# A change to a kernel

A Trainium2 kernel in raw Bass. Each change is traced through the code before it is run; then its result is given, and at the end why.

## The inputs

From the reference program:

~~~python
kernel_name = 'mk_metaformer_d1_conv_nhwc512_r4_04e763'
~~~

The reference program's inputs, by name, type and shape:

~~~text
x: float32 [4, 32, 49, 128]
L0_conv_Wq: float32 [128, 128]
L0_conv_Wk: float32 [128, 128]
L0_conv_Wv: float32 [128, 128]
L0_conv_Wp: float32 [128, 128]
L0_conv_bp: float32 [128]
L0_conv_wq: float32 []
L0_conv_wk: float32 []
L0_conv_wv: float32 []
L0_conv_wa: float32 []
L0_conv_wp: float32 []
L0_ffn_Wg: float32 [128, 8]
L0_ffn_W1: float32 [8, 128, 512]
L0_ffn_b1: float32 [8, 512]
L0_ffn_W2: float32 [8, 512, 128]
L0_ffn_b2: float32 [8, 128]
~~~

## The kernel

This version passes the check below. Parts that the changes do not touch are left out, as marked.

~~~python
from contextlib import ExitStack
import concourse.bass as bass
from concourse import mybir
ALU = mybir.AluOpType
ACT = mybir.ActivationFunctionType
# ... lines 6 to 11 stand in the diff
        self.engine, self.semaphore, self.base, self.count = engine, semaphore, 0, 0
    def mark(self, instruction):
        instruction.then_inc(self.semaphore, 1)
        self.count += 1
        return self.count
    def wait(self, mark):
        self.engine.wait_ge(self.semaphore, self.base + mark)
def metaformer_block(nc, x, Wq, Wk, Wv, Wp, bp, lif_w, Wg, W1, b1, W2, b2, out):
    T, B, N, C = x.shape
    TB = T * B
    E, _, HID = W1.shape
    HB = HID // 128
    HEADS = 8
    D = C // HEADS
    NPAD = 64
    PAIRS = TB // 2
    LN1_EPS, LN2_EPS, GATE_EPS = 1e-6, 1e-5, 1e-6
    TOK = TB * N
    TILES = TOK // 128
    R = 7
    G = TILES // R
    SB = 8
    BLOCKS = TB // SB
    BC = SB * N
    LAG = 7
    SLOTS = BLOCKS + LAG
    assert C == 128 and TB == 128 and HID % 128 == 0 and TOK % (128 * R) == 0 and N <= NPAD and BC <= 512
# ... lines 39 to 44 stand in the diff
        return W * g // BC
    def norm2_block(g):
# ... lines 47 to 53 stand in the diff
            if (norm1_slot[g] + 1 if norm1_slot[g] > -1 else -1) == slot:
                got += [("turn", 0, g, c) for c in range(2)]
        if slot + 1 < BLOCKS:
# ... lines 57 to 65 stand in the diff
                + [(1, g) for g in range(G) if norm2_slot[g] == slot])
    norm_order = [x for s in range(-1, END) for x in norms(s)]
    norm_rank = {x: i for i, x in enumerate(norm_order)}
    item_rank, ring = {}, {}
    for s in range(-1, END):
        ring[s] = ring_items(s)
        for it in ring[s]:
            item_rank[it] = len(item_rank)
    ctx = ExitStack()
    with ctx:
        def sb(name, shape, dt=F32):
            return ctx.enter_context(nc.sbuf_tensor(name, shape, dt))
        def sem(name):
            return ctx.enter_context(nc.semaphore(name))
        PS = ctx.enter_context(nc.psum_tensor("PS", [128, 8, 512], F32))
        RING, KVT_BANK, KV_BANK, Y_BANK, PERM_BANK = 0, 2, 3, 5, 7
        X = sb("X", [128, TILES, C])
        XD = sb("XD", [128, R, C])
        XN = sb("XN", [128, R, C])
        xT = sb("xT", [128, TOK])
        spikes = [sb(f"spikes{i}", [128, 3, SB, NPAD], BF16) for i in range(2)]
        H = [sb(f"H{i}", [128, SB, 4, N]) for i in range(3)]
# ... lines 88 to 91 left out
        KV = [sb(f"KV{i}", [128, 4, 2, 128], BF16) for i in range(2)]
        Y = sb("Y", [128, C, PAIRS], F16)
        HY = sb("HY", [128, N, B])
        VY = sb("VY", [128, N, B])
        ysp = [sb(f"ysp{i}", [128, B, N], BF16) for i in range(2)]
        osp = sb("osp", [128, TOK], BF16)
        shift = sb("shift", [128, 2, 304], F16)
        mask = sb("mask", [128, HEADS, D])
        identf = sb("identf", [128, 128])
        identb = sb("identb", [128, 128], BF16)
        ones = HY[:].rearrange("p n b -> p (n b)")[:, 0:608].rearrange("p (a b) -> p a b", a=2)
# ... lines 103 to 112 left out
        ln = sb("ln", [128, 2, 6, TILES])
        Wg_s = sb("Wg_s", [128, E])
        W1_s = sb("W1_s", [128, E, HID])
        W2_s = sb("W2_s", [128, E, HB, C])
# ... lines 117 to 131 stand in the diff
        ffn_in = sem("ffn_in")
        consts = sem("consts")
        dve = sem("dve_step")
# ... lines 135 to 144 left out
        xn_ready = sem("xn_ready")
        xt_turned = sem("xt_turned")
        ring_done = sem("ring_done")
        ring_copied = sem("ring_copied")
# ... lines 149 to 154 left out
        y_copied = sem("y_copied")
# ... lines 156 to 160 left out
        osp_turned = sem("osp_turned")
        res_added = sem("res_added")
# ... lines 163 to 173 stand in the diff
        PERM = [(n, min(n + 14, N)) for n in range(0, N, 14)]
        @block.sync
        def _(sp):
            for g in range(G):
                sp.dma_start(X[:, R * g:R * g + R, :], x_v[:, R * g:R * g + R, :]).then_inc(x_in[g], 16)
            sp.dma_start(W1_s[:], W1.rearrange("e c h -> c e h")).then_inc(ffn_in, 16)
            sp.dma_start(W2_s[:], W2.rearrange("e (b h) c -> h e b c", h=128)).then_inc(ffn_in, 16)
            sp.dma_start(b1r[:], b1.rearrange("e (b h) -> (e b) h", h=128)).then_inc(ffn_in, 16)
            sp.dma_start(b2b[:], b2.rearrange("e c -> (e c)").partition_broadcast(128)
                         .rearrange("p (e c) -> p e c", c=C)).then_inc(ffn_in, 16)
# ... lines 184 to 189 stand in the diff
            sp.wait_ge(stored, 16 * G)
        @block.gpsimd
        def _(pool):
            steps = Steps(pool, pools)
# ... lines 194 to 196 left out
            pool.memset(Y[:], 0.0).then_inc(consts, 1)
            steps.wait(3)
            one = ones[:, 0, 0:128]
            pool.affine_select(out=identf[:], in_=one, compare_op=ALU.is_equal, fill=0.0, base=0,
                               pattern=[[-1, 128]], channel_multiplier=1).then_inc(consts, 1)
            pool.affine_select(out=identb[:], in_=one, compare_op=ALU.is_equal, fill=0.0, base=0,
                               pattern=[[-1, 128]], channel_multiplier=1).then_inc(consts, 1)
            pool.affine_select(out=shift[:], in_=ones, compare_op=ALU.is_equal, fill=0.0, base=127,
                               pattern=[[-64, 2], [-1, 304]], channel_multiplier=1).then_inc(pools, 1)
            steps.count += 1
            steps.wait(steps.count)
            pool.memset(shift[64:128, 0, :], 0.0).then_inc(consts, 1)
            pool.memset(shift[0:64, 1, :], 0.0).then_inc(consts, 1)
            pool.wait_ge(consts, 5)
            m1 = pool.affine_select(out=mask[:], in_=ones[:, 0, 0:128].rearrange("p (h d) -> p h d", d=D),
                                    compare_op=ALU.is_ge, fill=0.0, base=0,
                                    pattern=[[-D, HEADS], [0, D]], channel_multiplier=1)
            m = steps.mark(m1)
            steps.wait(m)
            pool.affine_select(out=mask[:], in_=mask[:], compare_op=ALU.is_ge, fill=0.0, base=D - 1,
# ... lines 217 to 223 stand in the diff
                if k:
# ... lines 225 to 234 stand in the diff
                for i, w in enumerate((Wq, Wk, Wv, Wp)):
                    act.dma_start(wrow[:, i, :], w).then_inc(w_in, 16)
                act.dma_start(lw[:], lif_w.partition_broadcast(128)).then_inc(w_in, 16)
                act.dma_start(bp_c[:], bp.rearrange("(c a) -> c a", a=1)).then_inc(w_in, 16)
                act.dma_start(Wg_s[:], Wg).then_inc(w_in, 16)
            act.wait_ge(w_in, 16 * 7)
            nc.scalar.activation(sg[:], lw[:], ACT.Exp, scale=-1.0).then_inc(lw_exp, 1)
            act.wait_ge(w_turned, 1)
            nc.scalar.activation(wT[:].rearrange("p a c -> p (a c)"), PS[:, 0, :], ACT.Copy).then_inc(w_ready, 1)
            act.wait_ge(sg_ready, 1)
            def spread(phase, g):
                act.wait_ge(var_ready, norm_rank[phase, g] + 1)
                cols = slice(R * g, R * g + R)
                nc.scalar.activation(ln[:, phase, 4, cols], ln[:, phase, 3, cols], ACT.Sqrt,
                                     bias=(lneps1, lneps2)[phase][:], scale=1.0 / C).then_inc(std_ready, 1)
            def copy_item(item):
# ... lines 251 to 254 left out
                if kind == "turn":
                    k0, k1 = (R * b + x for x in CUTS[c])
                    nc.scalar.activation(xT[:, 128 * k0:128 * k1], bank[:, 0:128 * (k1 - k0)],
                                         ACT.Copy).then_inc(ring_copied, 1)
# ... lines 259 to 263 left out
                src = bank[:, 0:BC].rearrange("p (s n) -> p s n", n=N)
                if w == 3:
                    nc.scalar.activation(dst, src, ACT.Identity, scale=sg[:, 4:5],
                                         bias=bsg[:, 0:1]).then_inc(ring_copied, 1)
                else:
                    nc.scalar.activation(dst, src, ACT.Copy, scale=sg[:, w:w + 1]).then_inc(ring_copied, 1)
            def copy_kvt(i):
# ... lines 271 to 273 left out
                nc.scalar.activation(KVT[i % 2][:].rearrange("p w a c -> p (w a c)"), PS[:, KVT_BANK, :].bitcast(BF16),
                                     ACT.Copy).then_inc(kvt_copied, 1)
            def copy_y(i):
                for half in range(2):
                    act.wait_ge(y_done, 2 * i + half + 1)
                    for par in range(2):
                        rows = slice(64 * par, 64 * par + N)
                        src = PS[rows, Y_BANK + half, :].rearrange("p (i h c) -> p i h c", i=2, h=2)[:, :, par, :]
                        p0 = 4 * i + 2 * half
                        nc.scalar.activation(Y[rows, :, p0:p0 + 2].rearrange("p c i -> p i c"), src,
                                             ACT.Copy, scale=D ** -0.5).then_inc(y_copied, 1)
            def copy_perm(t):
                if t:
                    act.wait_ge(hy_used, t)
                for c, (n0, n1) in enumerate(PERM):
                    act.wait_ge(perm_done, len(PERM) * t + c + 1)
                    k = n1 - n0
# ... lines 291 to 296 stand in the diff
                        spread(*x_)
                for it in ring[slot]:
                    copy_item(it)
# ... lines 300 to 302 left out
                    if slot % BT == 0:
                        copy_perm(slot // BT - 1)
# ... lines 305 to 325 stand in the diff
            do = steps.mark
            do(v.memset(lneps1[:], LN1_EPS))
            do(v.memset(lneps2[:], LN2_EPS))
            def chain(ins):
                steps.wait(do(ins))
# ... lines 331 to 335 left out
            v.tensor_tensor(bsg[:], bp_c[:], sg[:, 4:5], ALU.mult).then_inc(sg_ready, 1)
            def norm_stats(phase, g):
                for k in range(R * g, R * g + R):
                    last = do(v.bn_stats(stats[:, k, :], X[:, k, :]))
                steps.wait(last)
# ... lines 341 to 348 left out
                v.scalar_tensor_tensor(l[:, 3, :], l[:, 1, :], C / 4.0, l[:, 2, :], ALU.mult,
                                       ALU.add).then_inc(var_ready, 1)
            def norm_spread(phase, g):
                l = ln[:, phase, :, R * g:R * g + R]
                v.wait_ge(std_ready, norm_rank[phase, g] + 1)
                v.reciprocal(l[:, 5, :], l[:, 4, :]).then_inc(rstd_ready, 1)
            def add_residual(g):
                v.wait_ge(osp_turned, g + 1)
                rows = X[:, R * g:R * g + R, :].rearrange("p n c -> p (n c)")
                v.wait_ge(xn_ready, norm_rank[0, g] + 1)
                v.tensor_tensor(rows, PS[:, PERM_BANK, :].bitcast(BF16)[:, 0:W], rows,
                                ALU.add).then_inc(res_added, 1)
# ... lines 361 to 363 left out
            chain(v.tensor_copy(wpT[:, 0, :], WpT))
            chain(v.tensor_tensor(wres[:, 0, :], WpT, wpT[:, 0, :], ALU.subtract))
# ... lines 366 to 371 stand in the diff
            steps.wait(steps.count)
            for w, col in enumerate((0, 1, 2, 4)):
                do(v.tensor_scalar(OM[:, w, :], OM[:, w, :], osg[:, col:col + 1], None, ALU.mult))
            v.memset(VY[:], 0.0).then_inc(wp_split, 1)
            steps.wait(steps.count)
            def mask_kv(i):
# ... lines 378 to 380 left out
                src = PS[:, KV_BANK:KV_BANK + 2, :].rearrange("p h (i c) -> p h i c", i=4)
                dst = KV[i % 2][:].rearrange("p i h c -> p h i c")
                mb = mask[:].rearrange("p h d -> p (h d)").unsqueeze(1).to_broadcast([128, 8, 128])
                mb = mb.rearrange("p (h i) c -> p h i c", h=2)
                v.tensor_tensor(dst, src, mb, ALU.mult).then_inc(kv_masked, 1)
            def y_lif(t):
                v.wait_ge(perm_copied, len(PERM) * (t + 1))
                if t >= 2:
                    v.wait_ge(ring_done, item_rank["qkv", 3, BT * (t - 1) - 1, 0] + 1)
                flat = lambda a: a[:].rearrange("p n b -> p (n b)")
                chain(v.scalar_tensor_tensor(flat(HY), flat(VY), osg[:, 3:4], flat(HY), ALU.mult, ALU.add))
                v.tensor_scalar(ysp[t % 2][:].rearrange("p b n -> p n b"), HY[:], 1.0, None,
# ... lines 393 to 399 stand in the diff
                    hi = 4 if slot >= LAG else 3
                    h, cur = H[slot % 3], slice(lo, hi)
                    last = ("qkv", 3, slot - LAG, 0) if slot >= LAG else ("qkv", 2, slot, 0)
                    v.wait_ge(ring_copied, item_rank[last] + 1)
                    for st in range(SB):
# ... lines 405 to 409 left out
                        steps.wait(m)
                        m = do(v.scalar_tensor_tensor(flat(VV[:, cur, :]), flat(h[:, st, cur, :]), 1.0,
                                                      flat(h[:, st, cur, :]), ALU.is_lt, ALU.mult))
                        steps.wait(m)
# ... lines 414 to 417 left out
                        steps.wait(m)
# ... lines 419 to 425 left out
                    if slot >= LAG:
# ... lines 427 to 430 left out
                        if slot >= BLOCKS:
                            v.wait_ge(osp_ready, ob + 1)
                            v.sem_inc(block_done, 1)
                for phase, g in norms(slot):
                    if phase == 0:
                        v.wait_ge(x_ready, g + 1)
                    else:
                        add_residual(g)
# ... lines 439 to 492 stand in the diff
            pe.wait_ge(w_in, 16 * 7)
            for i in range(4):
                m = pe.transpose(PS[:, 0, i * 128:i * 128 + 128], wrow[:, i, :], identf[:])
            m.then_inc(w_turned, 1)
            pe.wait_ge(w_ready, 1)
            def ring_item(item):
                kind, w, b, c = item
                n = item_rank[item]
                bank = PS[:, RING + n % 2, :]
                if n >= 2:
# ... lines 503 to 511 stand in the diff
                        pe.sem_inc(xt_turned, 1)
                elif w < 3:
                    g = (BC * (b + 1) - 1) // W
                    pe.wait_ge(ring_copied, item_rank["turn", 0, g, 1] + 1)
                    pe.matmul(bank[:, 0:BC], wT[:, w, :], xT[:, BC * b:BC * b + BC], start=True,
                              stop=True).then_inc(ring_done, 1)
                else:
                    t = b // BT
                    pe.wait_ge(ysp_ready, t + 1)
                    src = ysp[t % 2][:, SB * (b % BT):SB * (b % BT) + SB, :].rearrange("p b n -> p (b n)")
# ... lines 522 to 524 left out
            def pair(w, p):
                p *= 2
                return spikes[p // SB % 2][:, w, p % SB:p % SB + 2, :].rearrange("p h n -> p (h n)")
# ... lines 528 to 537 left out
            def key_value(i):
# ... lines 539 to 541 left out
                for a in range(4):
                    for par in range(2):
                        rows = slice(64 * par, 64 * par + N)
                        m = pe.matmul(PS[:, KV_BANK + par, a * 128:a * 128 + 128], KVT[i % 2][rows, 0, a, :],
                                      KVT[i % 2][rows, 1, a, :], start=True, stop=True)
                m.then_inc(kv_done, 1)
            def query(i):
                pe.wait_ge(kv_masked, i + 1)
                for half in range(2):
                    if i:
                        pe.wait_ge(y_copied, 4 * (i - 1) + 2 * half + 2)
                    for a in range(2):
                        m = pe.matmul(PS[:, Y_BANK + half, a * 256:a * 256 + 256], pair(0, 4 * i + 2 * half + a),
                                      KV[i % 2][:, 2 * half + a, :, :].rearrange("p h c -> p (h c)"), start=True,
                                      stop=True)
                    m.then_inc(y_done, 1)
            perm_bank_users = [0, 0]
            def permute(t):
                pe.wait_ge(y_copied, 4 * BT * (t + 1))
# ... lines 561 to 577 left out
            def turn_out(g):
# ... lines 579 to 583 left out
                perm_bank_users[1] += 1
                for r in range(R):
                    k = R * g + r
# ... lines 587 to 592 stand in the diff
                    if phase:
                        turn_out(g)
                for it in ring[slot]:
                    ring_item(it)
                if 1 <= slot <= BLOCKS:
                    turn_kv(slot - 1)
                    key_value(slot - 1)
# ... lines 600 to 635 stand in the diff
    import numpy as np
    import concourse.bacc as bacc
# ... lines 638 to 651 left out
~~~

## The check

Each version is built for the chip and then run in the instruction-level simulator with its race detector on. The run must end, and the outputs must be finite and agree with the reference within bounds. A version can fail by a data race, a semaphore race, a deadlock, NaN or inf, wrong values, a read of memory that it has not written, or a refusal by the build. The simulator fills memory that was never written with NaN and refuses most reads of bytes that still belong to an earlier tile. The race detector takes semaphore waits and drains, with what follows from them, as order. Queue order serves between TensorE's matmuls and transposes, except in the row-tile case below; on another engine it does not order a compute instruction's write after an earlier compute instruction's read, whatever the distance. It also counts as data races, when nothing orders them, two engines on one PSUM bank and 32-partition quadrant, reads included; two matmuls from different row tiles of one tiling mode into one bank and quadrant; and two Pool instructions in which different Q7 cores both read or both write the same 16 partitions, the cores being counted from each operand's start partition. A wait on an engine's compute instruction covers its earlier compute instructions. Most reads of SBUF or PSUM bytes last written under another tensor's name are refused, padding included.

## Change 1, to the kernel above

~~~diff
--- before.py
+++ after.py
@@ -6,6 +6,7 @@
 AX = mybir.AxisListType
 F32 = mybir.dt.float32
 BF16 = mybir.dt.bfloat16
+I32 = mybir.dt.int32
 F16 = mybir.dt.float16
 class Steps:
     def __init__(self, engine, semaphore):
@@ -39,6 +40,16 @@
     W = R * 128
     CUTS = [(0, 4), (4, R)]
     BT = BLOCKS // T
+    ROWS = 256
+    HALVES = ROWS // 128
+    CAP = TOK + ROWS
+    PIECES = 2 * TOK // ROWS + E - 1
+    PIECES += PIECES % 2
+    PAYLOAD = C + 2
+    SKIPPED = 2.0 ** 20
+    COUNTS = -(-TOK // ROWS)
+    assert 2 * TOK % ROWS == 0
+    AHEAD = 2
     x_v = x.rearrange("t b n c -> (t b n) c").rearrange("(k p) c -> p k c", p=128)
     out_v = out.rearrange("t b n c -> (t b n) c").rearrange("(k p) c -> p k c", p=128)
     def norm1_block(g):
@@ -47,7 +58,9 @@
         return (W * (g + 1) - 1) // BC
     norm1_slot = {g: norm1_block(g) - 3 for g in range(G)}
     norm2_slot = {g: norm2_block(g) + LAG + 1 for g in range(G)}
-    END = max(norm2_slot.values()) + 2
+    END = max(norm2_slot.values()) + 4
+    def gate_group(slot, behind):
+        return [g for g in range(G) if norm2_slot[g] + behind == slot]
     def ring_items(slot):
         got = []
         for g in range(G):
@@ -57,9 +70,8 @@
             got += [("qkv", w, slot + 1, 0) for w in range(3)]
         if 0 <= slot + 1 - LAG < BLOCKS:
             got.append(("qkv", 3, slot + 1 - LAG, 0))
-        for g in range(G):
-            if norm2_slot[g] + 1 == slot:
-                got += [("turn", 1, g, c) for c in range(2)]
+        for g in gate_group(slot, 1):
+            got += [("turn", 1, g, c) for c in range(2)]
         return got
     def norms(slot):
         return ([(0, g) for g in range(G) if max(norm1_slot[g], -1) == slot]
@@ -117,15 +129,48 @@
         b1r = sb("b1r", [E * HB, 128])
         b1c = sb("b1c", [128, E * HB])
         b2b = sb("b2b", [128, E, C])
-        g1 = sb("g1", [128, 6, TILES])
         rank = sb("rank", [128, E])
-        score = sb("score", [128, TILES, E])
+        score = sb("score", [128, TILES, 2])
+        XG = [sb(f"XG{i}", [128, R, PAYLOAD]) for i in range(2)]
+        pad_rows = sb("pad_rows", [128, HALVES, PAYLOAD])
+        twice_token = sb("twice_token", [128, TILES])
+        gate = sb("gate", [128, 7, R, E])
+        gate1 = sb("gate1", [128, 6, R])
+        chosen = sb("chosen", [128, R + 1, E], BF16)
+        before = sb("before", [128, 128], BF16)
+        all_ones = sb("all_ones", [128, 128], BF16)
+        filled = sb("filled", [128, E])
+        place = [sb(f"place{i}", [128, 2, R], I32) for i in range(2)]
+        upto = sb("upto", [128, E, E])
+        region = sb("region", [128, E])
+        counts_at = sb("counts_at", [128, COUNTS])
+        piece_no = sb("piece_no", [128, PIECES])
+        tally = sb("tally", [128, E, COUNTS])
+        passed = sb("passed", [128, 2, PIECES, E])
+        count1 = sb("count1", [128, 5, E])
+        piece_rank = sb("piece_rank", [128, PIECES])
+        piece_f = sb("piece_f", [128, 2, PIECES])
+        piece_expert = sb("piece_expert", [128, PIECES], I32)
+        piece_start = sb("piece_start", [128, PIECES], I32)
+        region_end = sb("region_end", [128, E], I32)
+        rows_in = [sb(f"rows_in{i}", [128, HALVES, PAYLOAD]) for i in range(2)]
+        rows_T = [sb(f"rows_T{i}", [128, ROWS]) for i in range(2)]
+        rows_out = [sb(f"rows_out{i}", [128, HALVES, C]) for i in range(2)]
+        target = [sb(f"target{i}", [128, HALVES], I32) for i in range(2)]
+        b1_now = [sb(f"b1_now{i}", [128, HB]) for i in range(2)]
         lneps1 = sb("lneps1", [128, 1])
         lneps2 = sb("lneps2", [128, 1])
         free = Y[:].rearrange("p c n -> p (c n)").bitcast(F32)
-        hid = [free[:, i * HB * 512:(i + 1) * HB * 512].rearrange("p (b c) -> p b c", b=HB) for i in range(2)]
-        gt = osp[:].bitcast(F32)[:, 0:6 * TILES * E].rearrange("p (k n e) -> p k n e", k=6, e=E)
-        XD2 = H[0][:].rearrange("p s w n -> p (s w n)")[:, 0:1024].rearrange("p (k a c) -> p k a c", k=2, c=C)
+        hid = [free[:, i * HB * ROWS:(i + 1) * HB * ROWS].rearrange("p (b c) -> p b c", b=HB) for i in range(2)]
+        w_now = [free[:, (2 + i) * HB * ROWS:(3 + i) * HB * ROWS].rearrange("p (l c) -> p l c", l=2)
+                 for i in range(2)]
+        shares = ([xT[:, i * 2 * W:(i + 1) * 2 * W] for i in range(3)]
+                  + [W1_s[:].rearrange("p e h -> p (e h)")[:, i * 2 * W:(i + 1) * 2 * W] for i in range(2)]
+                  + [W2_s[:].rearrange("p e b c -> p (e b c)")[:, i * 2 * W:(i + 1) * 2 * W] for i in range(2)])
+        shares = [a.rearrange("p (n k c) -> p n k c", k=2, c=C) for a in shares]
+        by_expert = nc.dram_tensor("by_expert", (E * CAP + ROWS, PAYLOAD), F32, kind="Internal").ap()
+        by_token = nc.dram_tensor("by_token", (2 * TOK, C), F32, kind="Internal").ap()
+        by_token_v = by_token.rearrange("(n p k) c -> p n k c", p=128, k=2)
         x_in = [sem(f"x_in{g}") for g in range(G)]
         x_ready = sem("x_ready")
         w_in = sem("w_in")
@@ -163,11 +208,26 @@
         logits_done = sem("logits_done")
         gate_in = sem("gate_in")
         gate_exp = sem("gate_exp")
-        score_ready = sem("score_ready")
+        logits_used = sem("logits_used")
+        chosen_ready = sem("chosen_ready")
+        ranked = sem("ranked")
+        place_ready = sem("place_ready")
+        scattered = [sem(f"scattered{i}") for i in range(2)]
+        pieces_ready = sem("pieces_ready")
+        padded = sem("padded")
+        piece_in = [sem(f"piece_in{i}") for i in range(2)]
+        piece_read = sem("piece_read")
+        piece_turned = sem("piece_turned")
+        piece_copied = sem("piece_copied")
+        w1_set = sem("w1_set")
+        w2_set = sem("w2_set")
+        b1_set = sem("b1_set")
         up_done = sem("up_done")
         gelu_done = sem("gelu_done")
         down_done = sem("down_done")
-        y_added = sem("y_added")
+        rows_ready = sem("rows_ready")
+        rows_sent = [sem(f"rows_sent{i}") for i in range(2)]
+        shares_in = [sem(f"shares_in{g}") for g in range(G)]
         out_ready = sem("out_ready")
         stored = sem("stored")
         block = ctx.enter_context(nc.Block())
@@ -184,6 +244,28 @@
             for g in range(G):
                 sp.wait_ge(x_in[g], 16)
                 sp.sem_inc(x_ready, 1)
+            sp.wait_ge(pieces_ready, 1)
+            pad_src = pad_rows[:]
+            for e in range(E):
+                end = sp.value_load(region_end[0:1, e:e + 1], min_val=e * CAP, max_val=e * CAP + TOK)
+                sp.dma_start(by_expert[bass.ds(end, ROWS), :].rearrange("(p a) c -> p a c", a=HALVES),
+                             pad_src).then_inc(padded, 16)
+            sp.dma_start(by_expert[E * CAP:E * CAP + ROWS, :].rearrange("(p a) c -> p a c", a=HALVES),
+                         pad_src).then_inc(padded, 16)
+            sp.wait_ge(padded, 16 * (E + 1))
+            for i in range(2):
+                sp.wait_ge(scattered[i], 16 * 2 * R * ((G + 1 - i) // 2))
+            with sp.Fori(0, PIECES // 2) as i:
+                for b in range(2):
+                    start = sp.value_load(piece_start[0:1, bass.ds(2 * i + b, 1)], min_val=0, max_val=E * CAP)
+                    sp.wait_ge(piece_read, 2 * i + b + 1)
+                    sp.dma_start(rows_in[b][:], by_expert[bass.ds(start, ROWS), :]
+                                 .rearrange("(p a) c -> p a c", a=HALVES)).then_inc(piece_in[b], 16)
+            for b in range(2):
+                sp.wait_ge(rows_sent[b], 16 * HALVES * (PIECES // 2))
+            sp.wait_ge(down_done, PIECES + AHEAD)
+            for g in range(G):
+                sp.dma_start(shares[g], by_token_v[:, R * g:R * g + R]).then_inc(shares_in[g], 16)
             for g in range(G):
                 sp.wait_ge(out_ready, g + 1)
                 sp.dma_start(out_v[:, R * g:R * g + R, :], X[:, R * g:R * g + R, :]).then_inc(stored, 16)
@@ -217,7 +299,22 @@
                                pattern=[[D, HEADS], [0, D]], channel_multiplier=-1).then_inc(consts, 1)
             pool.iota(rank[:], pattern=[[-1, E]], base=E, channel_multiplier=0,
                       allow_small_or_imprecise_dtypes=True).then_inc(consts, 1)
-            for k, (phase, g) in enumerate(norm_order):
+            pool.memset(all_ones[:], 1.0).then_inc(consts, 1)
+            pool.affine_select(out=before[:], in_=one, compare_op=ALU.is_ge, fill=0.0, base=-1,
+                               pattern=[[1, 128]], channel_multiplier=-1).then_inc(consts, 1)
+            pool.affine_select(out=upto[:], in_=ones[:, 0, 0:E * E].rearrange("p (e f) -> p e f", f=E),
+                               compare_op=ALU.is_ge, fill=0.0, base=0, pattern=[[1, E], [-1, E]],
+                               channel_multiplier=0).then_inc(consts, 1)
+            for table, pattern, channel in ((twice_token, [[256, TILES]], 2), (region, [[CAP, E]], 0),
+                                            (counts_at, [[ROWS, COUNTS]], 0), (piece_no, [[1, PIECES]], 0)):
+                pool.iota(table[:], pattern=pattern, base=0, channel_multiplier=channel,
+                          allow_small_or_imprecise_dtypes=True).then_inc(consts, 1)
+            pool.memset(chosen[:], 0.0).then_inc(consts, 1)
+            m = steps.mark(pool.memset(pad_rows[:], 0.0))
+            steps.wait(m)
+            pool.memset(pad_rows[:, :, C:C + 1], SKIPPED).then_inc(consts, 1)
+            def normalise(phase, g):
+                k = norm_rank[phase, g]
                 rows = X[:, R * g:R * g + R, :]
                 bc = lambda row: ln[:, phase, row, R * g:R * g + R].unsqueeze(2).to_broadcast([128, R, C])
                 pool.wait_ge(rstd_ready, k + 1)
@@ -225,10 +322,39 @@
                     pool.wait_ge(xn_ready, k)
                 m = steps.mark(pool.tensor_tensor(XD[:], rows, bc(0), ALU.subtract))
                 steps.wait(m)
-                if k:
-                    pool.wait_ge(xt_turned, k)
-                pool.tensor_tensor(XN[:], XD[:], bc(5), ALU.mult).then_inc(xn_ready, 1)
-        NCONST = 7
+                if phase == 0:
+                    if g:
+                        pool.wait_ge(xt_turned, max(norm_rank[0, g - 1] + 1, 1))
+                    dst = XN[:]
+                else:
+                    if g >= 2:
+                        pool.wait_ge(scattered[g % 2], 16 * 2 * R * (g // 2))
+                        pool.wait_ge(xt_turned, norm_rank[1, g - 2] + 1)
+                    m = steps.mark(pool.tensor_copy(XG[g % 2][:, :, C], twice_token[:, R * g:R * g + R]))
+                    steps.wait(m)
+                    dst = XG[g % 2][:, :, 0:C]
+                pool.tensor_tensor(dst, XD[:], bc(5), ALU.mult).then_inc(xn_ready, 1)
+            def scatter(g):
+                pool.wait_ge(place_ready, 2 * g + 2)
+                pool.wait_ge(xn_ready, norm_rank[1, g] + 1)
+                for r in range(R):
+                    for k in range(2):
+                        pool.indirect_dma_start(by_expert, bass.IndirectOffsetOnAxis(
+                            ap=place[g % 2][:, k, r:r + 1], axis=0), XG[g % 2][:, r, :], None).then_inc(scattered[g % 2], 16)
+            for slot in range(-1, END):
+                for x_ in norms(slot):
+                    normalise(*x_)
+                for g in gate_group(slot, 3):
+                    scatter(g)
+            with pool.Fori(0, PIECES // 2) as i:
+                for b in range(2):
+                    pool.wait_ge(piece_read, AHEAD + 2 * i + b + 1)
+                    pool.wait_ge(rows_ready, AHEAD + 2 * i + b + 1)
+                    for a in range(HALVES):
+                        pool.indirect_dma_start(by_token, bass.IndirectOffsetOnAxis(
+                            ap=target[b][:, a:a + 1], axis=0), rows_out[b][:, a, :], None,
+                            bounds_check=2 * TOK - 1, oob_is_err=False).then_inc(rows_sent[b], 16)
+        NCONST = 16
         @block.scalar
         def _(act):
             with nc.allow_non_contiguous_dma(reason="a column of biases"):
@@ -291,6 +417,10 @@
                     src = PS[:, PERM_BANK, 0:k * B].rearrange("p (n h j) -> p n h j", n=k, h=2)
                     dst = HY[:, n0:n1, :].rearrange("p n (j h) -> p n h j", h=2)
                     nc.scalar.activation(dst, src, ACT.Copy, scale=sg[:, 3:4]).then_inc(perm_copied, 1)
+            def gate_exponents(g):
+                act.wait_ge(gate_in, g + 1)
+                nc.scalar.activation(gate[:, 1], gate[:, 0], ACT.Exp).then_inc(gate_exp, 1)
+                nc.scalar.activation(gate1[:, 2], gate1[:, 1], ACT.Exp).then_inc(gate_exp, 1)
             for slot in range(-1, END):
                 if slot < 0:
                     for x_ in norms(slot):
@@ -305,21 +435,27 @@
                 if slot >= 0:
                     for x_ in norms(slot):
                         spread(*x_)
-            act.wait_ge(gate_in, 1)
-            nc.scalar.activation(gt[:, 1], gt[:, 0], ACT.Exp).then_inc(gate_exp, 1)
-            k = 0
-            for g in range(G):
-                for c0, c1 in CUTS:
-                    for e in range(E):
-                        for hb in range(HB):
-                            act.wait_ge(up_done, k + 1)
-                            if k >= 2 * HB:
-                                act.wait_ge(down_done, k // HB - 1)
-                            cols = slice(0, 128 * (c1 - c0))
-                            nc.scalar.activation(hid[(k // HB) % 2][:, hb, cols], PS[:, hb, cols],
-                                                 ACT.Gelu, bias=b1c[:, e * HB + hb:e * HB + hb + 1]
-                                                 ).then_inc(gelu_done, 1)
-                            k += 1
+                for g in gate_group(slot, 2):
+                    gate_exponents(g)
+            def copy_turned(j, b):
+                act.wait_ge(piece_turned, j + 1)
+                act.wait_ge(up_done, HB * (j + 1))
+                nc.scalar.activation(rows_T[b][:], PS[:, 6 + b, 0:ROWS], ACT.Copy).then_inc(piece_copied, 1)
+            def gelu(j, b):
+                act.wait_ge(down_done, j + 1)
+                act.wait_ge(b1_set, j + 1)
+                for hb in range(HB):
+                    act.wait_ge(up_done, HB * (j + AHEAD) + hb + 1)
+                    nc.scalar.activation(hid[b][:, hb, :], PS[:, hb, b * ROWS:b * ROWS + ROWS], ACT.Gelu,
+                                         bias=b1_now[b][:, hb:hb + 1]).then_inc(gelu_done, 1)
+            copy_turned(0, 0)
+            with act.Fori(0, PIECES // 2 - 1) as i:
+                for b in range(2):
+                    copy_turned(2 * i + b + 1, 1 - b)
+                    gelu(2 * i + b, b)
+            copy_turned(PIECES - 1, 1)
+            gelu(PIECES - 2, 0)
+            gelu(PIECES - 1, 1)
         @block.vector
         def _(v):
             steps = Steps(v, dve)
@@ -366,6 +502,8 @@
             chain(v.tensor_copy(wpT[:, 1, :], wres[:, 0, :]))
             chain(v.tensor_tensor(wres[:, 1, :], wres[:, 0, :], wpT[:, 1, :], ALU.subtract))
             m = do(v.tensor_copy(wpT[:, 2, :], wres[:, 1, :]))
+            v.sem_inc(piece_read, AHEAD)
+            v.sem_inc(rows_ready, AHEAD)
             steps.wait(m)
             do(v.memset(OM[:], 1.0))
             do(v.memset(U[:], 0.0))
@@ -393,7 +531,59 @@
                                 ALU.is_ge).then_inc(ysp_ready, 1)
                 v.scalar_tensor_tensor(flat(VY), flat(HY), 1.0, flat(HY), ALU.is_lt, ALU.mult).then_inc(hy_used, 1)
                 v.wait_ge(hy_used, t + 1)
+            small = PS[:, PERM_BANK, 448:512].rearrange("p (r e) -> p r e", e=E)
+            lg = small[:, 0:R, :]
+            rk = rank[:].unsqueeze(1).to_broadcast([128, R, E])
+            bc = lambda a: a.unsqueeze(2).to_broadcast([128, R, E])
+            def choose(g):
+                d, ex, t, hit1, d2, hit2 = (gate[:, k] for k in range(6))
+                top, top2, e2, r1, r2, _ = (gate1[:, k] for k in range(6))
+                v.wait_ge(logits_done, g + 1)
+                chain(v.tensor_reduce(top, lg, AX.X, ALU.max))
+                chain(v.tensor_tensor(d, lg, bc(top), ALU.subtract))
+                chain(v.scalar_tensor_tensor(t, d, 0.0, rk, ALU.is_ge, ALU.mult))
+                chain(v.tensor_reduce(r1, t, AX.X, ALU.max))
+                if g >= 2:
+                    v.wait_ge(scattered[g % 2], 16 * 2 * R * (g // 2))
+                do(v.tensor_copy(XG[g % 2][:, :, C + 1], r1))
+                chain(v.tensor_tensor(hit1, t, bc(r1), ALU.is_equal))
+                chain(v.scalar_tensor_tensor(d2, hit1, -1e30, d, ALU.mult, ALU.add))
+                v.tensor_reduce(top2, d2, AX.X, ALU.max).then_inc(gate_in, 1)
+                v.wait_ge(gate_in, g + 1)
+                chain(v.tensor_tensor(t, d2, bc(top2), ALU.is_equal))
+                chain(v.tensor_tensor(t, t, rk, ALU.mult))
+                chain(v.tensor_reduce(r2, t, AX.X, ALU.max))
+                chain(v.tensor_tensor(hit2, t, bc(r2), ALU.is_equal))
+                v.tensor_tensor(chosen[:, 0:R, :], hit1, hit2, ALU.add).then_inc(chosen_ready, 1)
+            def rank_rows(g):
+                d, ex, t, hit1, d2, hit2, t2 = (gate[:, k] for k in range(7))
+                top, top2, e2, r1, r2, den = (gate1[:, k] for k in range(6))
+                share = score[:, R * g:R * g + R, :]
+                v.wait_ge(gate_exp, 2 * g + 2)
+                a = do(v.tensor_reduce(den, ex, AX.X, ALU.add))
+                v.wait_ge(ranked, g + 1)
+                b = do(v.tensor_tensor(t, small[:, 0:R, :], filled[:].unsqueeze(1).to_broadcast([128, R, E]),
+                                       ALU.add))
+                steps.wait(a)
+                a = do(v.scalar_tensor_tensor(den, den, GATE_EPS, e2, ALU.mult, ALU.add))
+                steps.wait(b)
+                do(v.tensor_tensor(filled[:], small[:, R, :], filled[:], ALU.add))
+                b = do(v.tensor_tensor(d2, t, hit1, ALU.mult))
+                c = do(v.tensor_tensor(t2, t, hit2, ALU.mult))
+                steps.wait(a)
+                a = do(v.tensor_scalar(den, den, 1.0, None, ALU.add))
+                if g >= 2:
+                    v.wait_ge(scattered[g % 2], 16 * 2 * R * (g // 2))
+                steps.wait(b)
+                with nc.allow_low_precision(reason="whole numbers below 2 ** 24"):
+                    v.tensor_reduce(place[g % 2][:, 0, :], d2, AX.X, ALU.add).then_inc(place_ready, 1)
+                    steps.wait(c)
+                    v.tensor_reduce(place[g % 2][:, 1, :], t2, AX.X, ALU.add).then_inc(place_ready, 1)
+                steps.wait(a)
+                chain(v.reciprocal(share[:, :, 0], den))
+                chain(v.tensor_tensor(share[:, :, 1], e2, share[:, :, 0], ALU.mult))
             v.wait_ge(consts, NCONST)
+            chain(v.tensor_copy(filled[:], region[:]))
             for slot in range(-1, END):
                 if 0 <= slot < SLOTS:
                     lo = 0 if slot < BLOCKS else 3
@@ -439,54 +629,83 @@
                     norm_stats(phase, g)
                 for x_ in norms(slot):
                     norm_spread(*x_)
-            bc = lambda a: a.unsqueeze(2).to_broadcast([128, TILES, E])
-            v.wait_ge(logits_done, 1)
-            lg = PS[:, 0, 0:TILES * E].rearrange("p (n e) -> p n e", e=E)
-            rk = rank[:].unsqueeze(1).to_broadcast([128, TILES, E])
-            chain(v.tensor_reduce(g1[:, 0, :], lg, AX.X, ALU.max))
-            v.tensor_tensor(gt[:, 0], lg, bc(g1[:, 0, :]), ALU.subtract).then_inc(gate_in, 1)
-            v.wait_ge(gate_exp, 1)
-            ex = gt[:, 1]
-            chain(v.tensor_reduce(g1[:, 1, :], ex, AX.X, ALU.add))
-            def first_largest(src, m, hit):
-                chain(v.tensor_reduce(m, src, AX.X, ALU.max))
-                chain(v.tensor_tensor(gt[:, 2], src, bc(m), ALU.is_equal))
-                chain(v.tensor_tensor(gt[:, 2], gt[:, 2], rk, ALU.mult))
-                chain(v.tensor_reduce(g1[:, 5, :], gt[:, 2], AX.X, ALU.max))
-                chain(v.tensor_tensor(hit, gt[:, 2], bc(g1[:, 5, :]), ALU.is_equal))
-            first_largest(ex, g1[:, 2, :], gt[:, 3])
-            chain(v.scalar_tensor_tensor(gt[:, 4], gt[:, 3], -2.0, ex, ALU.mult, ALU.add))
-            first_largest(gt[:, 4], g1[:, 3, :], gt[:, 5])
-            chain(v.tensor_tensor(g1[:, 2, :], g1[:, 2, :], g1[:, 3, :], ALU.add))
-            chain(v.scalar_tensor_tensor(g1[:, 2, :], g1[:, 1, :], GATE_EPS, g1[:, 2, :], ALU.mult, ALU.add))
-            chain(v.reciprocal(g1[:, 4, :], g1[:, 2, :]))
-            chain(v.tensor_tensor(gt[:, 3], gt[:, 3], gt[:, 5], ALU.add))
-            chain(v.tensor_tensor(gt[:, 4], gt[:, 3], ex, ALU.mult))
-            chain(v.tensor_tensor(score[:], gt[:, 4], bc(g1[:, 4, :]), ALU.mult))
+                for g in gate_group(slot, 3):
+                    rank_rows(g)
+                for g in gate_group(slot, 2):
+                    choose(g)
+            spread_to = lambda a, n: a.unsqueeze(1).to_broadcast([128, n, E])
+            chain(v.tensor_tensor(count1[:, 0], filled[:], region[:], ALU.subtract))
+            chain(v.tensor_tensor(tally[:], counts_at[:].unsqueeze(1).to_broadcast([128, E, COUNTS]),
+                                  count1[:, 0].unsqueeze(2).to_broadcast([128, E, COUNTS]), ALU.is_lt))
+            chain(v.tensor_reduce(count1[:, 1], tally[:], AX.X, ALU.add))
+            chain(v.tensor_tensor(tally[:, :, 0:E], upto[:], spread_to(count1[:, 1], E), ALU.mult))
+            chain(v.tensor_reduce(count1[:, 2], tally[:, :, 0:E], AX.X, ALU.add))
+            chain(v.tensor_scalar(count1[:, 3], count1[:, 1], -float(ROWS), float(CAP), ALU.mult, ALU.add))
+            chain(v.tensor_tensor(passed[:, 0], piece_no[:].unsqueeze(2).to_broadcast([128, PIECES, E]),
+                                  spread_to(count1[:, 2], PIECES), ALU.is_ge))
+            chain(v.tensor_reduce(piece_f[:, 0], passed[:, 0], AX.X, ALU.add))
+            chain(v.tensor_scalar(piece_f[:, 0], piece_f[:, 0], E - 1.0, None, ALU.min))
+            chain(v.tensor_scalar(piece_rank[:], piece_f[:, 0], -1.0, float(E), ALU.mult, ALU.add))
+            chain(v.tensor_copy(piece_expert[:], piece_f[:, 0]))
+            chain(v.tensor_tensor(passed[:, 1], passed[:, 0], spread_to(count1[:, 3], PIECES), ALU.mult))
+            chain(v.tensor_reduce(piece_f[:, 1], passed[:, 1], AX.X, ALU.add))
+            chain(v.scalar_tensor_tensor(piece_f[:, 1], piece_no[:], float(ROWS), piece_f[:, 1], ALU.mult, ALU.add))
+            chain(v.tensor_scalar(piece_start[:], piece_f[:, 1], float(E * CAP), None, ALU.min))
+            chain(v.tensor_copy(region_end[:], filled[:]))
             v.wait_ge(ffn_in, 16 * 4)
             v.wait_ge(w_turned, 2)
-            v.tensor_copy(b1c[:], PS[:, 1, 0:E * HB]).then_inc(score_ready, 1)
-            v.wait_ge(xn_ready, 2 * G)
-            k = 0
+            v.tensor_copy(b1c[:], PS[:, 1, 0:E * HB]).then_inc(pieces_ready, 1)
+            v.wait_ge(pieces_ready, 1)
+            def expert_of(j):
+                return v.value_load(piece_expert[0:1, bass.ds(j, 1)], min_val=0, max_val=E - 1)
+            def set_w1(j, b, e):
+                v.wait_ge(up_done, HB * (j + 1))
+                v.tensor_copy(w_now[b][:, 0, :], W1_s[:].rearrange("p e h -> p (e h)")[:, bass.ds(e * HID, HID)]
+                              ).then_inc(w1_set, 1)
+            def set_w2(j, b, e):
+                v.wait_ge(down_done, j + 1)
+                v.tensor_copy(b1_now[b][:], b1c[:, bass.ds(e * HB, HB)]).then_inc(b1_set, 1)
+                v.tensor_copy(w_now[b][:, 1, :],
+                              W2_s[:].rearrange("p e b c -> p (e b c)")[:, bass.ds(e * HB * C, HB * C)]
+                              ).then_inc(w2_set, 1)
+            def set_target(j, b, i):
+                v.wait_ge(piece_turned, j + 1)
+                v.wait_ge(rows_sent[b], 16 * HALVES * i)
+                v.scalar_tensor_tensor(target[b][:], rows_in[b][:, :, C + 1], piece_rank[:, bass.ds(j, 1)],
+                                       rows_in[b][:, :, C], ALU.not_equal, ALU.add).then_inc(piece_read, 1)
+            def add_b2(j, b, i):
+                e = expert_of(j)
+                v.wait_ge(down_done, AHEAD + j + 1)
+                v.wait_ge(rows_sent[b], 16 * HALVES * i)
+                b2_e = b2b[:].rearrange("p e c -> p (e c)")[:, bass.ds(e * C, C)]
+                v.tensor_tensor(rows_out[b][:], PS[:, 4 + b, 0:ROWS].rearrange("p (a c) -> p a c", a=HALVES),
+                                b2_e.unsqueeze(1).to_broadcast([128, HALVES, C]), ALU.add).then_inc(rows_ready, 1)
+            for j in range(2):
+                e = expert_of(j)
+                set_w1(j, j, e)
+                set_w2(j, j, e)
+                set_target(j, j, 0)
+            with v.Fori(0, PIECES // 2 - 1) as i:
+                for b in range(2):
+                    e = expert_of(2 * i + b + 2)
+                    set_w1(2 * i + b + 2, b, e)
+                    add_b2(2 * i + b, b, i)
+                    set_w2(2 * i + b + 2, b, e)
+                    set_target(2 * i + b + 2, b, i + 1)
+            for b in range(2):
+                add_b2(PIECES - 2 + b, b, PIECES // 2 - 1)
             for g in range(G):
-                for c0, c1 in CUTS:
-                    for e in range(E):
-                        v.wait_ge(down_done, k + 1)
-                        for c in range(c1 - c0):
-                            n = R * g + c0 + c
-                            sc = score[:, n, e:e + 1]
-                            m = do(v.scalar_tensor_tensor(XD2[:, k % 2, c, :], b2b[:, e, :], sc, X[:, n, :],
-                                                          ALU.mult, ALU.add))
-                        steps.wait(m)
-                        for c in range(c1 - c0):
-                            n = R * g + c0 + c
-                            sc = score[:, n, e:e + 1]
-                            m = do(v.scalar_tensor_tensor(X[:, n, :], PS[:, 4 + k % 2, c * 128:c * 128 + 128], sc,
-                                                          XD2[:, k % 2, c, :], ALU.mult, ALU.add))
-                        steps.wait(m)
-                        v.sem_inc(y_added, 1)
-                        k += 1
-                v.sem_inc(out_ready, 1)
+                v.wait_ge(shares_in[g], 16)
+                for k in range(2):
+                    for r in range(R):
+                        n = R * g + r
+                        m = v.scalar_tensor_tensor(X[:, n, :], shares[g][:, r, k, :], score[:, n, k:k + 1], X[:, n, :],
+                                                   ALU.mult, ALU.add)
+                        if k == 0:
+                            do(m)
+                    if k == 0:
+                        steps.wait(steps.count)
+                m.then_inc(out_ready, 1)
         @block.tensor
         def _(pe):
             pe.wait_ge(consts, NCONST)
@@ -503,9 +722,10 @@
                     pe.wait_ge(ring_copied, n - 1)
                 if kind == "turn":
                     k0, k1 = CUTS[c]
+                    src = XG[b % 2] if w else XN
                     pe.wait_ge(xn_ready, norm_rank[w, b] + 1)
                     for r in range(k0, k1):
-                        m = pe.transpose(bank[:, (r - k0) * 128:(r - k0) * 128 + 128], XN[:, r, :], identf[:])
+                        m = pe.transpose(bank[:, (r - k0) * 128:(r - k0) * 128 + 128], src[:, r, 0:C], identf[:])
                     m.then_inc(ring_done, 1)
                     if c:
                         pe.wait_ge(ring_done, n + 1)
@@ -587,6 +807,24 @@
                     m = pe.transpose(PS[:, PERM_BANK, :].bitcast(BF16)[:, r * 128:r * 128 + 128],
                                      osp[:, k * 128:k * 128 + 128], identb[:])
                 m.then_inc(osp_turned, 1)
+            small = PS[:, PERM_BANK, 448:512].rearrange("p (r e) -> p r e", e=E)
+            def logits(g):
+                pe.wait_ge(ring_copied, item_rank["turn", 1, g, 1] + 1)
+                if g:
+                    pe.wait_ge(place_ready, 2 * g)
+                for r in range(R):
+                    n = R * g + r
+                    m = pe.matmul(small[:, r, :], xT[:, n * 128:n * 128 + 128], Wg_s[:], start=True, stop=True)
+                m.then_inc(logits_done, 1)
+            def count_before(g):
+                pe.wait_ge(chosen_ready, g + 1)
+                pe.matmul(small, before[:], chosen[:], start=True, stop=False)
+                for r in range(R):
+                    m = pe.matmul(small[:, r + 1:R + 1, :], all_ones[:],
+                                  chosen[:, r:r + 1, :].to_broadcast([128, R - r, E]), start=False, stop=(r == R - 1))
+                m.then_inc(ranked, 1)
+            pe.sem_inc(up_done, AHEAD * HB)
+            pe.sem_inc(down_done, AHEAD)
             pe.wait_ge(wp_split, 1)
             for slot in range(-1, END):
                 for phase, g in norms(slot):
@@ -600,36 +838,44 @@
                     query(slot - 1)
                     if slot % BT == 0:
                         permute(slot // BT - 1)
+                for g in gate_group(slot, 3):
+                    count_before(g)
+                for g in gate_group(slot, 1):
+                    logits(g)
             pe.wait_ge(ffn_in, 16 * 4)
             pe.wait_ge(ring_copied, len(item_rank))
             pe.transpose(PS[:, 1, 0:E * HB], b1r[:], identf[0:E * HB, 0:E * HB]).then_inc(w_turned, 1)
-            for n in range(TILES):
-                m = pe.matmul(PS[:, 0, n * E:n * E + E], xT[:, n * 128:n * 128 + 128], Wg_s[:], start=True, stop=True)
-            m.then_inc(logits_done, 1)
-            def up(k, g, c0, c1, e):
-                src = xT[:, 128 * (R * g + c0):128 * (R * g + c1)]
+            def turn_piece(j, b, i):
+                pe.wait_ge(piece_in[b], 16 * (i + 1))
+                for a in range(HALVES):
+                    m = pe.transpose(PS[:, 6 + b, a * 128:a * 128 + 128], rows_in[b][:, a, 0:C], identf[:])
+                m.then_inc(piece_turned, 1)
+            def up(j, b):
+                pe.wait_ge(w1_set, j + 1)
+                pe.wait_ge(piece_copied, j + 1)
                 for hb in range(HB):
-                    if k:
-                        pe.wait_ge(gelu_done, HB * (k - 1) + hb + 1)
-                    pe.matmul(PS[:, hb, 0:128 * (c1 - c0)], W1_s[:, e, hb * 128:hb * 128 + 128], src, start=True,
-                              stop=True).then_inc(up_done, 1)
-            def down(k, g, c0, c1, e):
-                pe.wait_ge(gelu_done, HB * (k + 1))
-                if k >= 2:
-                    pe.wait_ge(y_added, k - 1)
-                for c in range(c1 - c0):
+                    pe.matmul(PS[:, hb, b * ROWS:b * ROWS + ROWS], w_now[b][:, 0, hb * 128:hb * 128 + 128],
+                              rows_T[b][:], start=True, stop=True).then_inc(up_done, 1)
+            def down(j, b):
+                pe.wait_ge(w2_set, j + 1)
+                pe.wait_ge(rows_ready, j + 1)
+                pe.wait_ge(gelu_done, HB * (j + 1))
+                for a in range(HALVES):
                     for hb in range(HB):
-                        m = pe.matmul(PS[:, 4 + k % 2, c * 128:c * 128 + 128],
-                                      hid[k % 2][:, hb, c * 128:c * 128 + 128], W2_s[:, e, hb, :],
-                                      start=(hb == 0), stop=(hb == HB - 1))
+                        m = pe.matmul(PS[:, 4 + b, a * 128:a * 128 + 128], hid[b][:, hb, a * 128:a * 128 + 128],
+                                      w_now[b][:, 1, hb * C:hb * C + C], start=(hb == 0), stop=(hb == HB - 1))
                 m.then_inc(down_done, 1)
-            pe.wait_ge(score_ready, 1)
-            items = [(g, c0, c1, e) for g in range(G) for c0, c1 in CUTS for e in range(E)]
-            for k, it in enumerate(items):
-                up(k, *it)
-                if k:
-                    down(k - 1, *items[k - 1])
-            down(len(items) - 1, *items[-1])
+            turn_piece(0, 0, 0)
+            turn_piece(1, 1, 0)
+            up(0, 0)
+            with pe.Fori(0, PIECES // 2 - 1) as i:
+                for b in range(2):
+                    turn_piece(2 * i + b + 2, b, i + 1)
+                    up(2 * i + b + 1, 1 - b)
+                    down(2 * i + b, b)
+            up(PIECES - 1, 1)
+            down(PIECES - 2, 0)
+            down(PIECES - 1, 1)
 _INS = ["x", "L0_conv_Wq", "L0_conv_Wk", "L0_conv_Wv", "L0_conv_Wp", "L0_conv_bp", "lif_w", "L0_ffn_Wg",
         "L0_ffn_W1", "L0_ffn_b1", "L0_ffn_W2", "L0_ffn_b2"]
 def kernel(**inputs):
~~~

### Trace

1. Hunks in order.
- Helpers: adds ROWS=256, CAP, PIECES, AHEAD, `gate_group`; END grows by 2.
- Buffers: XG, gate, chosen, place, rows_*, w_now, shares, plus two DRAM tensors; `free` now holds w_now too.
- Semaphores: chosen_ready, ranked, place_ready, scattered, piece_*, rows_*.
- Sync: pads the regions, gathers pieces, loads the shares.
- Pool: new constants (NCONST 16), normalise into XN or XG, scatters.
- Scalar: per-group gate exponents, copy_turned, gelu.
- Vector: `choose`, `rank_rows`, piece tables, dynamic weight copies, final sum.
- Tensor: `logits` and `count_before` write PSUM bank 7 (PERM_BANK), columns 448:512; then the piece loop.

2. Sizes. `small = PS[:, PERM_BANK, 448:512]` viewed as `(r e)` needs (R+1)*E = 64, so E=8. Permute writes `0:k*B`, with k at most 14. TOK = 128N must be a multiple of 896, so N is a multiple of 7. The 14-row PERM pieces ending at column 448 give B=32 and T=4. The kernel text prints no N; a 7x7 image gives N=49. Then BC=392, BLOCKS=16, G=7, W=896, SLOTS=23.

3. Slots of the second norm. `norm2_block(g) = (W*(g+1)-1)//BC`: 895//392=2, 1791//392=4, 2687//392=6, 3583//392=9, then 11, 13, 15. Adding LAG+1=8 gives 10, 12, 14, 17, 19, 21, 23. The step is 2, except for 3 between g=2 and g=3. Hence `logits` run in slots 11, 13, 15, 18, 20, 22, 24; `choose` in 12, 14, 16, 19, 21, 23, 25; `count_before` and `rank_rows` in 13, 15, 17, 20, 22, 24, 26.

4. Do columns 448:512 collide in bytes with the other users of bank 7? Turn_out writes 896 bf16, which is 448 words; permute writes at most 448. The bytes are disjoint. The bank is shared all the same, and the Trainium skill's PSUM page says two engines on one bank and quadrant collide even at disjoint columns. So every PE write to bank 7 needs an order against every ACT or DVE access there.

5. Accumulation in `count_before`. The first matmul has start=True over all 64 columns, and the later ones have start=False over columns r+1 to R; PE puts nothing between them. The bits stay right. `chosen[:, R]` is zero from the memset, so row R becomes the total. The values hold.

6. First trip, g=0. PE slot 11: `logits(0)` waits on `ring_copied` of turn (1,0,1), which follows xn_ready, hence DVE's `add_residual(0)`. DVE slot 12: `add_residual(1)`, norm_stats, norm_spread, then `choose(0)` reading `lg`. Can PE `permute(2)`, also in slot 12, write during `choose(0)`? `norm_spread(1,1)` waits on std_ready, which ACT's `spread` raises after `copy_perm(2)` in the same slot, and that follows perm_done. Permute and its copy are therefore over before `choose(0)`. PE slot 13: `count_before(0)` waits for chosen_ready 1, raised after `add_residual(1)`. Ordered.

7. g=1: `choose(1)` runs in slot 14 after `add_residual(2)`; `count_before(1)` in slot 15 waits for chosen_ready 2. The same pattern holds. `logits(2)` follows in slot 15 after `pe.wait_ge(place_ready, 4)`, whose increments come from `rank_rows(1)` after its reads of `small`. Closed there.

8. g=2, where the step is 3. DVE slot 16: LIF for block 9, no norms (the first norms end at slot 10, and 16 is not in the second list), then `choose(2)` raises chosen_ready to 3. DVE slot 17: `add_residual(3)` waits `v.wait_ge(osp_turned, 4)` and reads `PS[:, PERM_BANK, :].bitcast(BF16)[:, 0:W]`; after that come the stats, the spread and `rank_rows(2)`.
PE slot 17: `turn_out(3)` raises osp_turned to 4, then `ring_item` of ("qkv", 3, 11, 0), then `count_before(2)`.

9. What holds `count_before(2)` back until `add_residual(3)` has read? Its only wait is `pe.wait_ge(chosen_ready, g + 1)`, which is 3, met in DVE slot 16, before `add_residual(3)`. The ring item waits for `ring_copied` at n-1, the copy of an item two back, and for ysp_ready 3; neither depends on res_added 4. There is no turn item in slot 17, since norm2_slot+1 is never 17. turn_kv, key_value and query need slot <= 16. No printed wait on res_added stands before `count_before`. So PE writes bank 7 columns 448:512 across all 128 partitions while DVE may be reading bank 7 columns 0:448. Both come right after turn_out(3), whose last transpose raises osp_turned to 4, with only one ring item between on PE. This is an unordered pair on one bank and quadrant.

10. The same gap elsewhere: `choose(2)` reads `lg` in DVE slot 16, while PE slot 16 issues `permute(3)` and slot 17 `turn_out(3)`. With norms(16) empty, the std_ready chain of step 6 is absent. Turn_out(3) needs block 9, which DVE finishes in the LIF part of slot 16, before `choose(2)`. The waits of permute and turn_out are left out, as is the place of y_lif, so this pair is only a likely second one.

11. Later groups. g=3: `choose(3)` in slot 19 after `add_residual(4)`, `count_before(3)` in slot 20. The step is 2 again, and the order holds.

12. Remaining places, briefly. XG: normalise waits scattered `16*14*(g//2)`, matching 14 DMAs of the earlier group of that parity. Its column C+1 write by DVE waits the same count. Scatter waits place_ready 2g+2 and xn_ready, and XG column C+1 is written in `choose`, before place_ready. Sync's final scattered counts are 4 groups of even and 3 of odd parity: (7+1-i)//2 gives 4 and 3. Sound.

13. Piece loop: PIECES = 49+7 = 56, 28 trips. `up` writes banks 0 to 3 while ACT's gelu reads the previous half of those banks. For `up(1)`, gelu(0) is still to read bank hb. Gelu waits `HB*(j+AHEAD)+hb+1`; since up_done starts at 8, gelu(0) needs 9+hb, which only up(1) reaches, so the bank's next write is done first. `up(2)` waits w1_set 3 and piece_copied 3, and `copy_turned(2)` stands on ACT after gelu(0) and before gelu(1). Ordered.

14. Weighing. The piece loop and the scatters hold where traced. The uneven step between groups 2 and 3 leaves `count_before(2)` free to run against `add_residual(3)` in bank 7, before any output exists, and a detector that goes by semaphores should report it on any schedule. It rests on N=49; no value error or hang was found ahead of it. The forecast is a data race on PSUM bank 7.

Verdict before the run: it fails with a data race (chance of passing: 10 in 100).

### Result

The version failed with a data race.

~~~text
PsumBankConflict: PSUM bank conflict (core 0): DVE READ(PS) and the earlier PE WRITE(PS) both use PSUM bank 7, partitions 0-31, and nothing orders them: the earlier instruction is PE instruction #1675 and engine DVE is only synchronized with PE instructions through #1585.
Prior Instruction I-5621 :  PE Matmult out=[dt.float32@PS_set+3952:[[4096, 128], [1, 16]]] in=[dt.float16@Y_set+2032:[[8192, 128], [1, 16]], dt.float16@shift_set+320:[[608, 128], [1, 128]]] start_tensor_calc=False stop_tensor_calc=True tile_size=(128, 128) tile_position=(0, 0) 
Current Instruction I-2571 : DVE TensorReduce wait:S[logits_done]>=3 out=[dt.float32@gate1_set:[[42, 128], [1, 7]]] in=[dt.float32@PS_set+4032:[[4096, 128], [8, 7], [1, 8]]] op=AluOpType.max axis=AxisListType.X  update:S[dve_step]++1
~~~

## Trying a fix

Step 10: DVE's logits_done>=3 read is choose(2), synchronized only through PE #1585; permute(3)'s #1675 is unordered. Permute must wait for chosen_ready 3, not DVE. Step 9's count_before needs res_added. Step 13 miscounts: gelu(0) needs only up(0), so up needs gelu_done per bank.

~~~diff
--- before.py
+++ after.py
@@ -838,6 +838,10 @@
                     query(slot - 1)
                     if slot % BT == 0:
+                        was_read = sum(norm2_slot[h] + 2 <= slot for h in range(G))
+                        if was_read and not norms(slot):
+                            pe.wait_ge(chosen_ready, was_read)
                         permute(slot // BT - 1)
                 for g in gate_group(slot, 3):
+                    pe.wait_ge(res_added, sum(norm2_slot[h] <= slot for h in range(G)))
                     count_before(g)
                 for g in gate_group(slot, 1):
@@ -851,8 +855,10 @@
                     m = pe.transpose(PS[:, 6 + b, a * 128:a * 128 + 128], rows_in[b][:, a, 0:C], identf[:])
                 m.then_inc(piece_turned, 1)
-            def up(j, b):
+            def up(j, b, prev):
                 pe.wait_ge(w1_set, j + 1)
                 pe.wait_ge(piece_copied, j + 1)
                 for hb in range(HB):
+                    if prev is not None:
+                        pe.wait_ge(gelu_done, HB * prev + hb + 1)
                     pe.matmul(PS[:, hb, b * ROWS:b * ROWS + ROWS], w_now[b][:, 0, hb * 128:hb * 128 + 128],
                               rows_T[b][:], start=True, stop=True).then_inc(up_done, 1)
@@ -868,11 +874,11 @@
             turn_piece(0, 0, 0)
             turn_piece(1, 1, 0)
-            up(0, 0)
+            up(0, 0, None)
             with pe.Fori(0, PIECES // 2 - 1) as i:
                 for b in range(2):
                     turn_piece(2 * i + b + 2, b, i + 1)
-                    up(2 * i + b + 1, 1 - b)
+                    up(2 * i + b + 1, 1 - b, 2 * i + b)
                     down(2 * i + b, b)
-            up(PIECES - 1, 1)
+            up(PIECES - 1, 1, PIECES - 2)
             down(PIECES - 2, 0)
             down(PIECES - 1, 1)
~~~

In slot 16 permute(3), and with it turn_out(3), follows the read in choose(2). Slot 12 keeps its old order, because a wait there would close a cycle through std_ready. count_before(2) follows add_residual(3), and each up follows the previous gelu on its bank. The new waits name work that needs no later PE step, so a deadlock is unlikely. The remaining risk is a hidden fault in the scatters, the padding or the register-driven loops. Chance of passing: 66 in 100.

The patched version passed the check.

The pass confirms that the reported pair is ordered and that no deadlock or further fault shows; the patched version was not run on a chip. The patch cures the fault and keeps the change. No run tested the `count_before` or `up` hunk alone. "Permute must wait for chosen_ready 3, not DVE" is too strong: DVE waiting for `perm_copied`, with `turn_out(3)` held back, was likely another way. Given up is `permute(3)` overlapping the rest of `choose(2)`.

## Why change 1 failed

The rule is the checker's: two engines on one PSUM bank and quadrant need an order, reads included, whatever the columns. `logits_done` speaks only for PE work up to `logits(2)`, not for a permute issued later.

Before the change the logits went to bank 0 after the slots, and `up` waited for `gelu_done`.

A chip would be harmed if the accesses overlap: the Trainium skill's PSUM page measured PSUM_COLLISION and wrong reads even at disjoint columns (not run for this kernel).

The trace in hindsight. Steps 4 and 10 decided it. Step 10 named the reported pair, but only as "a likely second one"; the message settles it. Step 10 leaned on left-out lines and step 2 guessed N.

Step 9's pair, `count_before(2)` against `add_residual(3)`, follows from the printed waits, as long as the left-out lines of `turn_out` and `ring_item` hold no wait that orders it. It was not reported; the patched version closes it with the `res_added` wait.

Step 13 is false: "needs 9+hb, which only up(1) reaches". `up_done` starts at 8 (HB=4), so `up(0)` brings it to 9 through 12. `piece_copied` 2 comes before `gelu(0)` on ACT, so `up(1)` may write a bank that `gelu(0)` reads: a missed race, which no run reported. `up(2)` against `gelu(1)` is open in the same way, since `piece_copied` 3 also comes before `gelu(1)`. So the closing "Ordered" of step 13 and step 14's "The piece loop and the scatters hold where traced" are false for the piece loop. The patched version's `gelu_done` wait in `up` removes both pairs.

To carry over. When a new reader or writer moves into spare columns of a PSUM bank already in use, pair it with every other engine's access to that bank in each slot, above all where a slot without norm work drops the wait that ordered the others.
